# A change to a kernel

A Trainium2 kernel in raw Bass. Each change is traced through the code before it is run; then its result is given, and at the end why.

## The inputs

From the reference program:

~~~python
kernel_name = 'mk_prb_d4_jaxref_r8_c8f0d7'
~~~

The reference program's inputs, by name, type and shape:

~~~text
L0_attn_hidden_states: float32 [4, 1024, 256]
L0_attn_w_qkv: float32 [768, 256]
L0_attn_b_qkv: float32 [768]
L0_ffn_Wsh_up: float32 [2, 256, 128]
L0_ffn_Wsh_down: float32 [2, 128, 256]
L0_ffn_Wrt_up: float32 [16, 256, 128]
L0_ffn_Wrt_down: float32 [16, 128, 256]
L0_ffn_W_router: float32 [256, 16]
L1_attn_wq: float32 [256, 256]
L1_attn_wk: float32 [256, 256]
L1_attn_wv: float32 [256, 256]
L1_attn_wo: float32 [256, 256]
L1_attn_lq1: float32 [32]
L1_attn_lk1: float32 [32]
L1_attn_lq2: float32 [32]
L1_attn_lk2: float32 [32]
L1_ffn_gate_cp: float32 [2033]
L1_ffn_up_cp: float32 [2033]
L1_ffn_down_cp: float32 [2033]
L2_attn_norm1_w: float32 [256]
L2_attn_norm1_b: float32 [256]
L2_attn_norm2_w: float32 [256]
L2_attn_norm2_b: float32 [256]
L2_attn_time_decay: float32 [256]
L2_attn_time_faaaa: float32 [256]
L2_attn_Wr: float32 [256, 256]
L2_attn_Wk: float32 [256, 256]
L2_attn_Wv: float32 [256, 256]
L2_attn_Wo: float32 [256, 256]
L2_attn_time_mix_r: float32 [1, 1, 256]
L2_attn_time_mix_k: float32 [1, 1, 256]
L2_attn_time_mix_v: float32 [1, 1, 256]
L2_attn_Wcr: float32 [256, 256]
L2_attn_Wck: float32 [256, 768]
L2_attn_Wcv: float32 [768, 256]
L2_attn_cm_mix: float32 [1, 1, 256]
L2_ffn_w_gate_up: float32 [2048, 256]
L2_ffn_w_proj: float32 [256, 1024]
L3_attn_w_qkv: float32 [768, 256]
L3_attn_b_qkv: float32 [768]
L3_attn_w_out: float32 [256, 256]
L3_attn_b_out: float32 [256]
L3_ffn_gate_w: float32 [8, 256]
L3_ffn_w_up: float32 [704, 256]
L3_ffn_w_gate: float32 [704, 256]
L3_ffn_w_down: float32 [256, 704]
L3_ffn_up_A: float32 [8, 16, 256]
L3_ffn_up_B: float32 [8, 704, 16]
L3_ffn_gate_A: float32 [8, 16, 256]
L3_ffn_gate_B: float32 [8, 704, 16]
L3_ffn_down_A: float32 [8, 16, 704]
L3_ffn_down_B: float32 [8, 256, 16]
~~~

## The kernel

This version passes the check below. Parts that the changes do not touch are left out, as marked.

~~~python
import concourse.bass as bass
from concourse import mybir
from contextlib import ExitStack, contextmanager
import numpy as np
F32 = mybir.dt.float32
F16 = mybir.dt.float16
BF16 = mybir.dt.bfloat16
F32R = mybir.dt.float32r
U32 = mybir.dt.uint32
ALU = mybir.AluOpType
ACT = mybir.ActivationFunctionType
AX = mybir.AxisListType
RMAX = bass.bass_isa.ReduceOp.max
RADD = bass.bass_isa.ReduceOp.add
B, S, D = 4, 1024, 256
P = 128
H = P // 2
NT = S // P
KD = D // P
CH = 512
NC = S // CH
TC = CH // P
HD = 16
NM = 16
LN_EPS = 1e-5
RMS_EPS = 1.1920929e-07
# ... lines 27 to 32 stand in the diff
M3 = -(-H3 // P)
LAMBDA_INIT = 0.2
NSEG = 6
GROUP = 64
ARENA = 49584
QT = 256
# ... lines 39 to 44 stand in the diff
def stage(nc, *names, pool=False):
    with ExitStack() as ctx:
        sems = [ctx.enter_context(nc.semaphore(n)) for n in names]
        with nc.Block(no_gpsimd_drain=not pool) as block:
            yield (block, *sems)
        for s in sems:
            nc.sync.sem_clear(s)
        nc.all_engine_barrier(sem_only=True)
class Steps:
    def __init__(self, engine, sem):
        self.engine, self.sem, self.count = engine, sem, 0
    def __call__(self, instruction):
        self.count += 1
        instruction.then_inc(self.sem, 1)
        self.engine.wait_ge(self.sem, self.count)
# ... lines 60 to 64 left out
def tiles_of(dram):
    return dram.rearrange("b (t p) n -> p (b t) n", p=P)
def fetch_next(sp, m, src, batch):
    sp.sem_clear(m.x_in)
    for chunk_stored in m.stored:
        sp.sem_clear(chunk_stored)
    sp.dma_start(m.x[:, :, :], tiles_of(src)[:, bass.ds(batch * NT + NT, NT), :]).then_inc(m.x_in, 16)
def store_sums(sp, m, dst, batch, added):
    for t in range(0, NT, TC):
        sp.wait_ge(added, t + TC)
        sp.dma_start(tiles_of(dst)[:, bass.ds(batch * NT + t, TC), :], m.acc[:, t:t + TC, :]).then_inc(m.stored[t // TC], 16)
class Arena:
    def __init__(self, tensor, start=0):
        self.tensor, self.at = tensor, start
    def take(self, *dims, dtype=F32):
        n = int(np.prod(dims))
        words = n if dtype in (F32, F32R, U32) else -(-n // 2)
        ap = self.tensor[:, self.at:self.at + words]
        self.at += words
        assert self.at <= self.tensor.shape[1], self.at
# ... lines 85 to 103 stand in the diff
                nonlocal n
                pool.affine_select(out=out, in_=out, compare_op=compare, fill=fill, base=base, pattern=pattern,
                                   channel_multiplier=channel_multiplier).then_inc(selected, 1)
                n += 1
                pool.wait_ge(selected, n)
# ... lines 109 to 116 left out
            for last in (H - 1, P - 1):
                place(m.mask_row[:, 1, H:P], ALU.not_equal, 0.0, -last, [[0, H]])
                place(m.mask_row[:, 1, 0:H], ALU.not_equal, 1.0, -last, [[0, H]])
# ... lines 120 to 125 stand in the diff
            dve.wait_ge(selected, 1)
            dve.tensor_copy(m.ident_h[:, :], m.ident[:, :])
            dve.tensor_copy(m.ident_b[:, :], m.ident[:, :])
        @block.sync
        def _(sp):
            sp.dma_start(m.x[:, :, :], rows(io.x[0])).then_inc(m.x_in, 16)
            for c in range(NC):
                sp.dma_start(m.sums[B, c * CH:(c + 1) * CH, :], io.x[B, c * CH:(c + 1) * CH, :]).then_inc(m.stored[c], 16)
            n = 0
            for i, (cos, sin) in enumerate(((io.cos0, io.sin0), (io.cos3, io.sin3))):
# ... lines 136 to 141 stand in the diff
        @block.sync
        def _(sp):
            for i in range(0, len(early), 2):
                sp.dma_start(*early[i]).then_inc(early_in[i] if isinstance(early_in, list) else early_in, 16)
            if fetch is not None:
                sp.wait_ge(m.x_in, 16)
                sp.sem_clear(m.x_in)
                sp.dma_start(m.x[:, :, :], rows(fetch[0])).then_inc(m.x_in, 16)
            for dst, src in late[0::2]:
                sp.dma_start(dst, src).then_inc(late_in, 16)
        @block.scalar
        def _(act):
            for i in range(1, len(early), 2):
                act.dma_start(*early[i]).then_inc(early_in[i] if isinstance(early_in, list) else early_in, 16)
            for dst, src in late[1::2]:
                act.dma_start(dst, src).then_inc(late_in, 16)
class Normalisation:
    SEMAPHORES = ("src_in", "stats", "std_in", "std_done", "rstd_in", "normed", "tile_turned", "pair_stored")
    def __init__(self, m, src, dst, dst_t, sems, fetched=False, bias=None, scale_w=None, scale_b=None, after=None):
        self.m, self.src, self.dst, self.dst_t, self.fetched, self.bias = m, src, dst, dst_t, fetched, bias
        self.scale_w, self.scale_b = scale_w, scale_b
        self.after = after
        self.bank = 4 if after is None else 0
# ... lines 165 to 170 left out
    def vector(self, dve, weights=None):
# ... lines 172 to 193 left out
    def tensor(self, pe):
        for t in range(NT):
            pe.wait_ge(self.normed, t + 1)
            for k in range(KD):
                at = (2 * k + t % 2) * P
                last = pe.transpose(self.m.ps[:, self.bank + t // 2, at:at + P], self.dst[:, t, k * P:(k + 1) * P],
                                    self.m.ident[:, :])
            last.then_inc(self.turned, 1)
# ... lines 202 to 226 left out
        def _(dve):
            norm.vector(dve)
        @block.tensor
        def _(pe):
            norm.tensor(pe)
        @block.scalar
        def _(act):
            norm.scalar(act)
# ... lines 235 to 238 left out
        first = Normalisation(m, m.acc, f.xn, m.xn_t, sems[:n], fetched=True)
# ... lines 240 to 242 left out
        def _(dve):
            first.vector(dve)
            second.vector(dve)
        @block.tensor
        def _(pe):
            first.tensor(pe)
            second.tensor(pe)
        @block.scalar
        def _(act):
            first.scalar(act)
            second.scalar(act)
        @block.gpsimd
        def _(pool):
            pool.memset(f.h_t[:, :, 0:1], 0.0)
# ... lines 257 to 264 left out
    half = HD // 2
# ... lines 266 to 405 left out
class MaximumPass:
    SEMAPHORES = ("score_pair_in", "score_pair_out", "max_steps", "max_split", "max_rows_set_0", "max_rows_set_1")
    def __init__(self, m, a, sems):
        self.m, self.a, self.maps = m, a, 4
        self.pair_in, self.pair_out, self.steps, self.split_done, *self.rows_set = sems
        self.step_count = 0
        self.items, self.done = [], {}
# ... lines 413 to 423 left out
        self.banks, self.share = [], {}
    def share_out(self, slots, group):
        total = 0.0
        for key, number, banks in slots:
# ... lines 428 to 435 left out
    def tensor_item(self, pe, n):
# ... lines 437 to 441 left out
        before = [i for i in range(n) if self.banks[i] == self.banks[n]]
# ... lines 443 to 450 left out
        _, g, j, qt, c = self.items[n]
# ... lines 452 to 454 left out
        if diag:
            for i in range(2):
                for odd in range(2):
                    half = slice(H * odd, H * odd + H)
                    pe.matmul(out[:, odd, w - P + H * i:w - P + H * i + H], m.mask_row[half, i, :],
                              m.mask_col[half, i, half], start=(i == 0), stop=False, skip_group_check=True)
        for odd in range(2):
            half = slice(H * odd, H * odd + H)
# ... lines 463 to 465 left out
    def step(self, dve, instruction):
        self.step_count += 1
        instruction.then_inc(self.steps, 1)
        dve.wait_ge(self.steps, self.step_count)
    def tensor_share(self, pe, key):
        for n in self.share.get(key, ()):
            self.tensor_item(pe, n)
    def vector_share(self, dve, key):
        for n in self.share.get(key, ()):
            self.vector_item(dve, n)
    def vector_start(self, dve):
        self.step(dve, dve.memset(self.a.mp[:, :, :, :], NEG))
    def vector_item(self, dve, n):
        a, out = self.a, self.pair_banks(n)
        dve.wait_ge(self.pair_in, n + 1)
        if self.items[n][0] == "turn":
            g = self.items[n][1]
            if g >= 2:
                dve.wait_ge(self.rows_set[g % 2], 16 * self.maps * (g // 2))
# ... lines 485 to 487 left out
        _, g, j, qt, c = self.items[n]
        w = min(CH, (qt + 1) * P - c * CH)
        dve.reduce_max(a.mp[:, 2 * j:2 * j + 2, qt, c], out[:, :, 0:w], AX.X).then_inc(self.pair_out, 1)
        if n in self.done:
            dve.wait_ge(self.pair_out, n + 1)
            mt = a.mt[:, g % 2, :, :].rearrange("p t (h s) -> p h t s", s=2)
# ... lines 494 to 511 stand in the diff
    units = [(c, g, kt) for c in range(NC) for g in range(groups) for kt in range(TC * (c + 1))]
    n_units = len(units)
    last_of = [max(n for n, u in enumerate(units) if u[:2] == (c, g)) for c in range(NC) for g in range(groups)]
# ... lines 515 to 527 left out
    def on_diagonal(n):
        return units[n][2] // TC == units[n][0]
    def first_query(n):
        c, g, kt = units[n]
# ... lines 532 to 539 stand in the diff
                fetch_next(sp, m, fetch, batch)
            if store is not None:
                store_sums(sp, m, store, batch, added)
        @block.tensor
        def _(pe):
            def score(v):
# ... lines 546 to 549 left out
                if v >= 2:
                    pe.wait_ge(exped, v - 1)
                for odd in range(2):
                    half = slice(H * odd, H * odd + H)
# ... lines 554 to 573 left out
            def turn(t, half):
# ... lines 575 to 636 left out
        def _(dve):
            step = Steps(dve, steps)
            keep = m.tri[:, :].unsqueeze(1).broadcast_to([P, 2, P])
            def add(t):
                dve.wait_ge(projected, t + 1)
                dve.scalar_tensor_tensor(m.acc[:, t, :], m.ps[:, project_bank(t), D:2 * D], out_scale, m.acc[:, t, :],
                                         ALU.mult, ALU.add).then_inc(added, 1)
# ... lines 644 to 648 left out
            def give(t, half):
# ... lines 650 to 654 left out
                sums = m.ps[:, turn_bank(u), :].rearrange("p (h c) -> p h c", c=width)
# ... lines 656 to 667 left out
                else:
# ... lines 669 to 678 left out
                    dve.tensor_tensor(y, y, a.z[:, half, :], ALU.subtract).then_inc(given, 1)
# ... lines 680 to 685 left out
                    add(t)
            def keep_sums(unit):
                dve.wait_ge(summed, last_of[unit] + 1)
# ... lines 689 to 695 stand in the diff
                    if on_diagonal(n):
                        dve.wait_ge(exped, v + 1)
                        diag = a.p[:, v % ring, :, q0:q0 + P]
# ... lines 699 to 707 left out
def attention_memory(m, ar, heads, vd, groups, ring):
# ... lines 709 to 718 left out
        a.mp = ar.take(4, NT, 2)
# ... lines 720 to 722 left out
    base = ar.at
# ... lines 724 to 732 left out
    a.xn = pre.take(NT, D)
# ... lines 734 to 738 left out
    ar = Arena(data)
    f.inter = ar.take(3, CH)
    f.gate = ar.take(2, CH)
    ar = Arena(parts)
# ... lines 743 to 745 left out
def gated_ffn(nc, m, f, wg, wu, wd, rms, batch, store):
    ni = F1 // P
    units = NC * ni
    with stage(nc, "x_high", "x_low", "upped", "silued", "gated", "high", "low", "square_even", "square_odd", "summed",
# ... lines 750 to 759 left out
        def _(sp):
            store_sums(sp, m, store, batch, added)
# ... lines 762 to 894 left out
        if rms:
            @block.gpsimd
            def _(pool):
                for n in range(units):
# ... lines 899 to 908 left out
                        pool.wait_ge(square_odd, n // 2 + 1)
                    if i >= 1:
                        if i >= 2:
# ... lines 912 to 933 stand in the diff
        if part == 0:
            self.step = Steps(dve, self.steps)
            lg = m.ps[:, 1, 0:NT * E_RT].rearrange("p (t e) -> p t e", e=E_RT)
            dve.wait_ge(self.logits, 1)
            self.step(dve.reduce_max(mx, lg, AX.X))
            dve.tensor_tensor(f.prob[:, :, :], lg, spread(), ALU.subtract).then_inc(self.shifted, 1)
        step = self.step
        if part == 1:
            dve.wait_ge(self.exped, 1)
# ... lines 943 to 945 left out
            for t in range(NT):
                dve.max(f.top[:, t, :], f.prob[:, t, :]).then_inc(self.steps, 1)
            step.count += NT
        if part == 2:
            dve.wait_ge(self.steps, step.count)
            for t in range(NT):
                dve.max_index(f.idx[:, t, :], f.top[:, t, :], f.prob[:, t, :]).then_inc(self.steps, 1)
            step.count += NT
# ... lines 954 to 1050 stand in the diff
               pool=True) as \
            (block, windows_in, basis_in_0, basis_in_1, formed, steps, turned, stored, split):
        basis_in = (basis_in_0, basis_in_1)
        basis_gu = io.basis.rearrange("s (t p) n -> t p s n", p=P)
        basis_d = io.basis.rearrange("s (h p c) n -> h c p s n", p=P, c=4)
        tiles = [("gu", t) for t in range(nt)] + [("d", t) for t in range(nt)]
        units = []
        for n, (kind, t) in enumerate(tiles):
# ... lines 1059 to 1065 left out
        def _(sp):
            for i, win in enumerate((io.win_gate, io.win_up)):
                sp.dma_start(f.win[:, i, :, :], rows(win)).then_inc(windows_in, 16)
            for h in range(KD):
                sp.dma_start(f.win[:, 2, 4 * h:4 * h + 4, :],
                             io.win_down.rearrange("(h p c) s -> h p c s", p=P, c=4)[h]).then_inc(windows_in, 16)
# ... lines 1072 to 1103 left out
        def _(act):
            for i, (n, win, out) in enumerate(units):
                act.wait_ge(turned, i + 1)
                turned_w = m.ps[:, i % 2, 0:D].rearrange("p (k n) -> p k n", k=KD)
                if i >= 2:
                    act.wait_ge(split, i - 1)
                act.activation(out[0], turned_w, ACT.Copy).then_inc(stored, 1)
                act.activation(f.whole[:, i % 2, :, :], turned_w, ACT.Copy).then_inc(stored, 1)
        @block.gpsimd
        def _(pool):
            for i, (n, win, out) in enumerate(units):
                pool.wait_ge(stored, 2 * (i + 1))
                pool.tensor_tensor(out[1], f.whole[:, i % 2, :, :], out[0].bitcast(F32), ALU.subtract).then_inc(split, 1)
# ... lines 1117 to 1120 left out
        def _(sp):
            for i, src in enumerate((io.lq1, io.lk1, io.lq2, io.lk2)):
                sp.dma_start(f.lqk[:, i, :], src.partition_broadcast(P)).then_inc(lam_in, 16)
# ... lines 1124 to 1134 left out
        def _(act):
            act.wait_ge(dots, 1)
            act.activation(m.small[:, 2:4], m.small[:, 0:2], ACT.Exp).then_inc(exped, 1)
# ... lines 1138 to 1187 left out
        def _(act):
            for u in range(len(outs)):
                act.wait_ge(turned, u + 1)
                act.activation(outs[u], m.ps[:, u % 4, :].bitcast(BF16)[:, 0:4 * P].rearrange("p (i n) -> p i n", n=P),
                               ACT.Copy).then_inc(stored, 1)
# ... lines 1193 to 1195 left out
        def _(dve):
            dve.wait_ge(*weights)
            dve.tensor_scalar(w.omix[:, :, :], w.mix[:, :, :], -1.0, 1.0, ALU.mult, ALU.add)
        @block.scalar
        def _(act):
            act.wait_ge(*weights)
            act.activation(w.decay[:, :], w.td[:, :], ACT.Exp).then_inc(steps, 1)
            act.wait_ge(steps, 1)
            act.activation(w.decay[:, :], w.decay[:, :], ACT.Exp, scale=-1.0)
            act.activation(w.bonus[:, :], w.tf[:, :], ACT.Exp)
# ... lines 1206 to 1218 left out
        def _(sp):
            fetch_next(sp, m, fetch, batch)
# ... lines 1221 to 1364 left out
        def _(pool):
            pool.wait_ge(maxes, 1)
            pool.partition_all_reduce(f.red_all[:, 0:2], f.red[:, 0:2], P, RMAX).then_inc(maxes_all, 1)
            pool.wait_ge(sums, 1)
            pool.partition_all_reduce(f.red_all[:, 2:4], f.red[:, 2:4], P, RADD).then_inc(sums_all, 1)
# ... lines 1370 to 1404 left out
        units = NQ * M3
        tiles = QT // P
        slots = []
# ... lines 1408 to 1411 left out
        mp = MaximumPass(m, a, max_sems)
# ... lines 1413 to 1440 left out
                        mp.tensor_share(pe, ("first", n))
# ... lines 1442 to 1476 left out
                        mp.tensor_share(pe, ("down", q))
# ... lines 1478 to 1534 left out
            def add(q):
                mp.vector_share(dve, ("down", q))
                dve.wait_ge(downed, q + 1)
                for j in range(tiles):
                    t = q * tiles + j
                    dve.tensor_tensor(m.acc[:, t, :], m.acc[:, t, :], m.ps[:, 3, j * D:(j + 1) * D],
                                      ALU.add).then_inc(added, 1)
# ... lines 1542 to 1571 left out
        def _(sp):
            fetch_next(sp, m, fetch, batch)
            mp.sync_rows(sp)
def program(nc, io, out):
    with ExitStack() as ctx:
        def sb(name, shape, dt=F32):
            return ctx.enter_context(nc.sbuf_tensor(name, shape, dt))
        m = Memory()
        m.ps = ctx.enter_context(nc.psum_tensor("ps", [P, 8, CH], F32))
        m.x = sb("x_next", [P, NT, D])
        m.sums = nc.dram_tensor("sums", (B + 1, S, D), F32, kind="Internal").ap()
        m.x_in = ctx.enter_context(nc.semaphore("next_in"))
        m.stored = [ctx.enter_context(nc.semaphore(f"sums_stored_{c}")) for c in range(NC)]
        m.ident = sb("ident", [P, P])
        m.ident_h = sb("ident_h", [P, P], F16)
        m.ident_b = sb("ident_b", [P, P], BF16)
        m.mask_row = sb("mask_row", [P, 2, P], BF16)
# ... lines 1589 to 1594 stand in the diff
        m.sin = sb("sin", [P, 2, NT, HD])
# ... lines 1596 to 1602 stand in the diff
        early_done, late_done = 0, 0
        @contextmanager
        def place(name, words, dt=F32):
            with nc.sbuf_tensor(name, [P, words], dt) as tensor:
                yield tensor
        def start(arena):
            ar = Arena(arena)
            m.acc = ar.take(NT, D)
            m.xn_t = ar.take(KD, S)
            return ar
        with place("arena0", ARENA) as arena:
# ... lines 1614 to 1643 stand in the diff
            ar = start(arena)
            wqkv = ar.take(KD, 3 * D)
            wo = ar.take(KD, D)
            turn = (ar.take(2 * NM * HD), ar.take(2 * NM * HD))
# ... lines 1648 to 1675 left out
        rest = ARENA - fixed - split
        with place("arena2", fixed) as arena, place("weights2", split, F32R) as parts:
# ... lines 1678 to 1688 left out
            late = [(w.wr, rows(io.wr2)), (w.wk, rows(io.wk2)), (w.wv, rows(io.wv2)), (w.wo, rows(io.wo2)),
# ... lines 1690 to 1791 left out
            def _(sp):
                for chunk_stored in m.stored:
                    sp.wait_ge(chunk_stored, 16)
# ... lines 1795 to 1814 left out
def lay_out(v):
    v = {k: np.asarray(x) for k, x in v.items()}
    t = np.ascontiguousarray
    x = v["L0_attn_hidden_states"]
    o = {"x": np.concatenate([x, np.zeros_like(x[:1])])}
    h = np.arange(NM)[:, None] * 3 * HD + np.arange(HD)[None, :]
# ... lines 1821 to 1828 stand in the diff
    o["cos3"], o["sin3"] = rotation_tables(1.0, S)
    for n in "qkvo":
        o[f"w{n}1"] = t(v[f"L1_attn_w{n}"].T)
# ... lines 1832 to 1838 left out
    for n, key in (("mix_r", "time_mix_r"), ("mix_k", "time_mix_k"), ("mix_v", "time_mix_v"), ("mix_c", "cm_mix"),
                   ("td", "time_decay"), ("tf", "time_faaaa"), ("n1w", "norm1_w"), ("n1b", "norm1_b"),
                   ("n2w", "norm2_w"), ("n2b", "norm2_b")):
# ... lines 1842 to 1865 left out
def kernel(**inputs):
# ... lines 1867 to 1870 left out
    io = Memory()
    io.__dict__.update({n: nc.dram_tensor(n, a.shape, mybir.dt.from_np(a.dtype), kind="ExternalInput").ap()
# ... lines 1873 to 1877 left out
~~~

## The check

Each version is built for the chip and then run in the instruction-level simulator with its race detector on. The run must end, and the outputs must be finite and agree with the reference within bounds. A version can fail by a data race, a semaphore race, a deadlock, NaN or inf, wrong values, a read of memory that it has not written, or a refusal by the build. The simulator fills memory that was never written with NaN and refuses most reads of bytes that still belong to an earlier tile.

## Change 1, to the kernel above

~~~diff
--- before.py
+++ after.py
@@ -27,6 +27,8 @@
 NEG = -1.0e30
 KEEP = 3.0e38
 E_SH, E_RT, F0 = 2, 16, 128
+SLOT_TILES = 2 * NT + E_RT
+EXPERT = 2 * KD * F0
 F1 = 1024
 F2 = 768
 H3, E3, R3 = 704, 8, 16
@@ -39,6 +41,9 @@
 NQ = S // QT
 MIXED = M3 + 4
 M_ROW = 48
+LEAD = 2
+COMBINED = 15
+WAITING = 20
 class Memory:
     pass
 @contextmanager
@@ -85,19 +90,28 @@
         return view(ap if dtype == ap.dtype else ap.bitcast(dtype), *dims)
 def rows(dram, p=P):
     return dram.rearrange("(k p) n -> p k n", p=p)
-def setup_constants(nc, m, io):
-    with stage(nc, "cleared", "selected", "psum_cleared", "tables_in", pool=True) as (block, cleared, selected, psum_cleared, tables_in):
+def setup_constants(nc, m, f, io):
+    with stage(nc, "cleared", "selected", "psum_cleared", "tables_in", "zeroed", pool=True) as \
+            (block, cleared, selected, psum_cleared, tables_in, zeroed):
         @block.gpsimd
         def _(pool):
             pool.memset(m.ident[:, :], 0.0).then_inc(cleared, 1)
             pool.memset(m.mask_row[:, :, :], 0.0).then_inc(cleared, 1)
             pool.memset(m.mask_col[:, :, :], 0.0).then_inc(cleared, 1)
             pool.memset(m.tri[:, :], KEEP).then_inc(cleared, 1)
+            pool.memset(f.before[:, :], 1.0).then_inc(cleared, 1)
+            pool.memset(f.ones[:, :], 1.0)
+            pool.memset(f.zeros[:, :], 0.0).then_inc(zeroed, 1)
+            pool.iota(f.full_tiles[:, :, :], [[0, E_RT], [P, NT]], base=0, channel_multiplier=0,
+                      allow_small_or_imprecise_dtypes=True)
+            pool.iota(f.tile_number[:, :, :], [[1, SLOT_TILES], [0, E_RT]], base=0, channel_multiplier=0,
+                      allow_small_or_imprecise_dtypes=True)
             pool.memset(m.ones_col[:, :], 1.0)
+            pool.memset(m.ones_row[:, :], 1.0)
             pool.iota(m.iota16[:, :], [[1, 16]], base=0, channel_multiplier=0, allow_small_or_imprecise_dtypes=True)
             pool.iota(m.iota_x[:, :], [[1, E3], [0, R3]], base=0, channel_multiplier=0,
                       allow_small_or_imprecise_dtypes=True)
-            pool.wait_ge(cleared, 4)
+            pool.wait_ge(cleared, 5)
             pool.affine_select(out=m.ident[:, :], in_=m.ident[:, :], compare_op=ALU.not_equal, fill=1.0,
                                base=0, pattern=[[-1, P]], channel_multiplier=1).then_inc(selected, 1)
             def place(out, compare, fill, base, pattern, channel_multiplier=1):
@@ -120,6 +134,8 @@
                 place(m.mask_col[:, 1, :], ALU.not_equal, NEG, -last, [[0, P]])
             pool.affine_select(out=m.tri[:, :], in_=m.tri[:, :], compare_op=ALU.is_ge, fill=0.0,
                                base=0, pattern=[[1, P]], channel_multiplier=-1).then_inc(selected, 1)
+            pool.affine_select(out=f.before[:, :], in_=f.before[:, :], compare_op=ALU.is_ge, fill=0.0,
+                               base=-1, pattern=[[1, P]], channel_multiplier=-1).then_inc(selected, 1)
         @block.vector
         def _(dve):
             dve.memset(m.ps[:, :, :], 0.0).then_inc(psum_cleared, 1)
@@ -136,6 +152,9 @@
                 sp.dma_start(m.cos[:, i, :, :], rows(cos)).then_inc(tables_in, 16)
                 sp.dma_start(m.sin[:, i, :, :], rows(sin)).then_inc(tables_in, 16)
                 n += 2
+            sp.wait_ge(zeroed, 1)
+            sp.dma_start(m.slots_x.rearrange("(i p) d -> p i d", p=P),
+                         f.zeros[:, :].unsqueeze(1).broadcast_to([P, SLOT_TILES, D])).then_inc(m.slots_zeroed, 16)
             sp.wait_ge(tables_in, 16 * n)
 def load_weights(nc, m, early, early_in, late=(), late_in=None, fetch=None):
     with stage(nc) as (block,):
@@ -494,18 +513,23 @@
             self.step(dve, dve.tensor_reduce(a.mf[:, :, :], a.mp[:, :, :, :], AX.X, ALU.max, negate=True))
             self.step(dve, dve.tensor_copy(mt[:, :, :, 0], a.mf[:, :, :]))
             dve.tensor_tensor(mt[:, :, :, 1], a.mf[:, :, :], mt[:, :, :, 0], ALU.subtract).then_inc(self.split_done, 1)
-    def sync_rows(self, sp):
-        for n, item in enumerate(self.items):
-            if item[0] == "turn":
-                g = item[1]
+    def sync_share(self, sp, key):
+        for n in self.share.get(key, ()):
+            if self.items[n][0] == "turn":
+                g = self.items[n][1]
                 sp.wait_ge(self.pair_out, n + 1)
                 for h in range(self.maps):
                     r0 = M_ROW + 64 * (h % 2)
                     sp.dma_start(self.a.q[r0:r0 + 2, (g * self.maps + h) // 2, :],
                                  self.a.mrow[2 * h:2 * h + 2, g % 2, :]).then_inc(self.rows_set[g % 2], 16)
+    def sync_end(self, sp):
         for rows_set in self.rows_set:
             sp.wait_ge(rows_set, 16 * NM // 2)
-def attention(nc, m, a, maps, width, wout, out_scale, batch, fetch=None, store=None):
+    def sync_rows(self, sp):
+        for key in self.share:
+            self.sync_share(sp, key)
+        self.sync_end(sp)
+def attention(nc, m, a, maps, width, wout, out_scale, batch, fetch=None, store=None, routed=None):
     groups, pairs = NM // maps, maps // 2
     ring = a.p.shape[1]
     lag = 2
@@ -532,8 +556,18 @@
         return max(kt * P, c * CH) - c * CH
     diagonals = [sum(on_diagonal(i) for i in range(n)) for n in range(n_units + 1)]
     with stage(nc, "scored", "exped", "masked", "summed", "evac", "turned", "steps", "given", "y_turned", "y_stored",
-               "projected", "added") as \
+               "projected", "added", pool=routed is not None) as \
             (block, scored, exped, masked, summed, evac, turned, steps, given, y_turned, y_stored, projected, added):
+        if routed is not None:
+            @block.gpsimd
+            def _(pool):
+                for made_stored in m.made_stored:
+                    pool.wait_ge(made_stored, 16 * SLOT_TILES // 8)
+                for t in range(NT):
+                    for r in range(2):
+                        pool.indirect_dma_start(routed.back[:, r, t, :], None, m.slots_y[:, :],
+                                                bass.IndirectOffsetOnAxis(routed.slot[:, r, t:t + 1], 0)
+                                                ).then_inc(m.combined_in, 16)
         @block.sync
         def _(sp):
             if fetch is not None:
@@ -689,7 +723,15 @@
                 if unit >= places:
                     dve.wait_ge(turned, halves * TC)
                 dve.tensor_copy(a.o[:, unit % places, :], m.ps[:, unit % 2, :]).then_inc(evac, 1)
+            def combine(t):
+                for r in range(2):
+                    step(dve.scalar_tensor_tensor(m.acc[:, t, :], routed.back[:, r, t, :], routed.top[:, t, r:r + 1],
+                                                  m.acc[:, t, :], ALU.mult, ALU.add))
             for block in range(n_blocks + lag):
+                if routed is not None and block == COMBINED:
+                    dve.wait_ge(m.combined_in, 16 * 2 * NT)
+                if routed is not None and 0 <= block - COMBINED < NT:
+                    combine(block - COMBINED)
                 for v in range(2 * block, 2 * block + 2) if block < n_blocks else ():
                     n = v // pairs
                     q0 = first_query(n)
@@ -912,22 +954,38 @@
                             pool.wait_ge(summed, adds(n - 1))
                         pool.tensor_tensor(f.acc[:, c, :], f.acc[:, c, :], f.sq[:, n % 2, :], ALU.add).then_inc(summed, 1)
 class Routing:
-    SEMAPHORES = ("logits", "route_steps", "shifted", "exped")
-    PARTS = 4
+    SEMAPHORES = ("logits", "route_steps", "shifted", "exped", "chosen", "ranked", "tiles_known", "placed")
+    PARTS = 5
     def __init__(self, m, f, w_router, sems):
         self.m, self.f, self.w_router = m, f, w_router
-        self.logits, self.steps, self.shifted, self.exped = sems
-    def tensor(self, pe):
+        (self.logits, self.steps, self.shifted, self.exped, self.chosen, self.ranked, self.tiles_known,
+         self.placed) = sems
+    def tensor_logits(self, pe):
         m = self.m
         for t in range(NT):
             for k in range(KD):
                 last = pe.matmul(m.ps[:, 1, t * E_RT:(t + 1) * E_RT], m.xn_t[:, k, t * P:(t + 1) * P],
                                  self.w_router[:, k, :], start=(k == 0), stop=(k == KD - 1))
         last.then_inc(self.logits, 1)
+    def tensor_ranks(self, pe, bank):
+        m, f = self.m, self.f
+        self.bank = bank
+        pe.wait_ge(self.chosen, 1)
+        flat = f.chosen[:, :, :].rearrange("p t e -> p (t e)")
+        pe.matmul(m.ps[:, bank, 0:NT * E_RT], f.before[:, :], flat, start=True, stop=False, skip_group_check=True)
+        for t in range(NT - 1):
+            later = NT - 1 - t
+            pe.matmul(m.ps[:, bank, (t + 1) * E_RT:NT * E_RT].rearrange("p (t e) -> p t e", e=E_RT), f.ones[:, :],
+                      f.chosen[:, t, :].unsqueeze(1).broadcast_to([P, later, E_RT]), start=False,
+                      stop=(t == NT - 2), skip_group_check=True)
+        for t in range(NT):
+            last = pe.matmul(m.ps[:, bank, NT * E_RT:(NT + 1) * E_RT], f.ones[:, :], f.chosen[:, t, :],
+                             start=(t == 0), stop=(t == NT - 1), skip_group_check=True)
+        last.then_inc(self.ranked, 1)
     def scalar(self, act):
         act.wait_ge(self.shifted, 1)
         act.activation(self.f.prob[:, :, :], self.f.prob[:, :, :], ACT.Exp).then_inc(self.exped, 1)
-    def vector(self, dve, part):
+    def vector(self, dve, part, bank=None):
         m, f = self.m, self.f
         mx = m.small[:, 0:NT]
         spread = lambda: mx.unsqueeze(2).broadcast_to([P, NT, E_RT])
@@ -954,97 +1012,231 @@
             dve.wait_ge(self.steps, step.count)
             step(dve.tensor_copy(f.idxf[:, :, :], f.idx[:, :, :]))
         if part == 3:
-            for t in range(NT):
-                for r, out in enumerate((f.gate_w, f.prob)):
-                    dve.tensor_scalar(out[:, t, :], m.iota16[:, :], f.idxf[:, t, r:r + 1], f.top[:, t, r:r + 1],
-                                      ALU.is_equal, ALU.mult).then_inc(self.steps, 1)
-            step.count += 2 * NT
+            numbers = m.iota16[:, :].unsqueeze(1).broadcast_to([P, NT, E_RT])
+            for r in range(2):
+                dve.tensor_tensor(f.one_hot[:, r, :, :], numbers,
+                                  f.idxf[:, :, r:r + 1].broadcast_to([P, NT, E_RT]), ALU.is_equal).then_inc(self.steps, 1)
+            step.count += 2
             dve.wait_ge(self.steps, step.count)
-            step(dve.tensor_tensor(f.gate_w[:, :, :], f.gate_w[:, :, :], f.prob[:, :, :], ALU.add))
-def experts(nc, m, f, a, w_router, wup, wdown, weights, batch, fetch):
-    ne = E_SH + E_RT
-    units = NC * ne
+            dve.tensor_tensor(f.chosen[:, :, :], f.one_hot[:, 0, :, :], f.one_hot[:, 1, :, :],
+                              ALU.add).then_inc(self.chosen, 1)
+        if part == 4:
+            counts = m.ps[:, bank, NT * E_RT:(NT + 1) * E_RT]
+            ranks = m.ps[:, bank, 0:NT * E_RT].rearrange("p (t e) -> p t e", e=E_RT)
+            need, upto, first = (f.few[:, i, :] for i in range(3))
+            dve.wait_ge(self.ranked, 1)
+            step(dve.tensor_tensor(f.over[:, :, :], counts.unsqueeze(2).broadcast_to([P, E_RT, NT]),
+                                   f.full_tiles[:, :, :], ALU.is_gt))
+            step(dve.tensor_reduce(need, f.over[:, :, :], AX.X, ALU.add))
+            step(dve.tensor_tensor_scan(upto, m.ones_row[:, 0:E_RT], need, 0.0, ALU.mult, ALU.add))
+            step(dve.tensor_tensor(first, upto, need, ALU.subtract))
+            step(dve.scalar_tensor_tensor(f.place[:, :, :], first.unsqueeze(1).broadcast_to([P, NT, E_RT]), float(P),
+                                          ranks, ALU.mult, ALU.add))
+            for r in range(2):
+                dve.tensor_tensor(f.one_hot[:, r, :, :], f.one_hot[:, r, :, :], f.place[:, :, :],
+                                  ALU.mult).then_inc(self.steps, 1)
+            step.count += 2
+            dve.wait_ge(self.steps, step.count)
+            step(dve.tensor_reduce(f.pos[:, :, :], f.one_hot[:, :, :, :], AX.X, ALU.add))
+            dve.tensor_copy(f.slot[:, :, :], f.pos[:, :, :]).then_inc(self.placed, 1)
+            step(dve.tensor_tensor(f.ended[:, :, :], f.tile_number[:, :, :],
+                                   upto.unsqueeze(1).broadcast_to([P, SLOT_TILES, E_RT]), ALU.is_ge))
+            step(dve.tensor_reduce(f.tile_of[:, :], f.ended[:, :, :], AX.X, ALU.add))
+            step(dve.tensor_scalar(f.tile_of[:, :], f.tile_of[:, :], float(E_RT - 1), float(E_SH), ALU.min, ALU.add))
+            dve.tensor_copy(f.tile_weights[:, :], f.tile_of[:, :]).then_inc(self.tiles_known, 1)
+def experts(nc, m, f, a, w_router, w_all, w_dram, weights, batch, fetch):
+    pairs = SLOT_TILES // 2
+    groups = pairs // 2
     n_max = len(MaximumPass.SEMAPHORES)
-    with stage(nc, "upped", "gelued", "downed", "added", *MaximumPass.SEMAPHORES, *Routing.SEMAPHORES) as \
-            (block, upped, gelued, downed, added, *sems):
+    with stage(nc, "upped", "gelued", "downed", "added", "scattered", "slots_in_0", "slots_in_1", "slots_in_2",
+               "slots_in_3", "weights_in_0", "weights_in_1", "weights_in_2", "weights_in_3", "turned", "turn_kept", "tile_upped", "tile_gelued", "tile_downed", "kept",
+               *MaximumPass.SEMAPHORES, *Routing.SEMAPHORES, pool=True) as \
+            (block, upped, gelued, downed, added, scattered, slots_in_0, slots_in_1, slots_in_2, slots_in_3,
+             weights_in_0, weights_in_1, weights_in_2, weights_in_3, turned,
+             turn_kept, tile_upped, tile_gelued, tile_downed, kept, *sems):
+        weights_in = (weights_in_0, weights_in_1, weights_in_2, weights_in_3)
+        slots_in = (slots_in_0, slots_in_1, slots_in_2, slots_in_3)
         mp = MaximumPass(m, a, sems[:n_max])
         routing = Routing(m, f, w_router, sems[n_max:])
-        lightly = Routing.PARTS
-        per_step = len(mp.items) / (units - lightly)
-        mp.share_out([((n, i), per_step / 2, (4, 6)) for n in range(lightly, units) for i in range(2)], 2)
-        def product(n, j):
+        ahead = [(("route", i), LEAD, (4, 6)) for i in range(Routing.PARTS)] + [(("scatter",), WAITING, (4, 6))]
+        rest = len(mp.items) - LEAD * Routing.PARTS - WAITING
+        mp.share_out(ahead + [(("tiles", i), rest / (pairs + 2), (4, 6)) for i in range(pairs + 2)], 2)
+        def product(j):
             return m.ps[:, 2 + j // 2, (j % 2) * D:(j % 2 + 1) * D]
+        def slots_of(dram, g):
+            return dram[g * 4 * P:(g + 1) * 4 * P, :].rearrange("(i p) d -> p i d", p=P)
         @block.tensor
         def _(pe):
-            def down(n, j):
-                c, e = divmod(n, ne)
-                if j == 0:
-                    pe.wait_ge(gelued, n + 1)
-                u = n * TC + j
-                if j % 2 == 0 and n >= 1:
-                    pe.wait_ge(added, u - TC + 2)
-                last = pe.matmul(product(n, j), f.mid[:, n % 3, j * P:(j + 1) * P], wdown[:, e, :],
-                                 start=True, stop=True)
-                if j % 2 == 1:
+            def up(c, e):
+                if c >= 1:
+                    pe.wait_ge(gelued, E_SH * (c - 1) + e + 1)
+                elif e == 1:
+                    pe.wait_ge(routing.shifted, 1)
+                for k in range(KD):
+                    last = pe.matmul(m.ps[:, e, :], w_all[:, e * EXPERT + k * F0:e * EXPERT + (k + 1) * F0],
+                                     m.xn_t[:, k, c * CH:(c + 1) * CH], start=(k == 0), stop=(k == KD - 1))
+                last.then_inc(upped, 1)
+            def down(c):
+                pe.wait_ge(gelued, E_SH * (c + 1))
+                for j in range(TC):
+                    if j % 2 == 0 and c >= 1:
+                        pe.wait_ge(added, TC * (c - 1) + j + 2)
+                    for e in range(E_SH):
+                        last = pe.matmul(product(j), f.mid[:, E_SH * c + e, j * P:(j + 1) * P],
+                                         w_all[:, e * EXPERT + KD * F0:(e + 1) * EXPERT], start=(e == 0),
+                                         stop=(e == E_SH - 1))
                     last.then_inc(downed, 1)
-            routing.tensor(pe)
+            def tile_turn(i):
+                g = i // 2
+                pe.wait_ge(slots_in[g % 4], 16 * (g // 4 + 1))
+                if i >= 1:
+                    pe.wait_ge(turn_kept, i)
+                for half in range(2):
+                    for k in range(KD):
+                        last = pe.transpose(m.ps[:, 0, (2 * k + half) * P:(2 * k + half + 1) * P],
+                                            f.slots[:, g % 4, 2 * (i % 2) + half, k * P:(k + 1) * P], m.ident[:, :])
+                last.then_inc(turned, 1)
+            def tile_up_products(i):
+                pe.wait_ge(weights_in[i % 4], 32 * (i // 4 + 1))
+                pe.wait_ge(turn_kept, i + 1)
+                if i >= 1:
+                    pe.wait_ge(tile_gelued, i)
+                for half in range(2):
+                    for k in range(KD):
+                        last = pe.matmul(m.ps[:, 1, half * P:(half + 1) * P], f.w_tile[:, i % 4, half, k * F0:(k + 1) * F0],
+                                         f.slots_t[:, i % 2, k, half * P:(half + 1) * P], start=(k == 0),
+                                         stop=(k == KD - 1))
+                last.then_inc(tile_upped, 1)
+            def tile_down(i):
+                pe.wait_ge(tile_gelued, i + 1)
+                if i >= 2:
+                    pe.wait_ge(kept, i - 1)
+                for half in range(2):
+                    last = pe.matmul(m.ps[:, 2 + i % 2, half * D:(half + 1) * D], f.tile_mid[:, i % 2, half * P:(half + 1) * P],
+                                     f.w_tile[:, i % 4, half, KD * F0:EXPERT], start=True, stop=True)
+                last.then_inc(tile_downed, 1)
+            routing.tensor_logits(pe)
             pe.wait_ge(*weights)
-            for n in range(units + 1):
-                if n < units:
-                    c, e = divmod(n, ne)
-                    if n == 1:
-                        pe.wait_ge(routing.shifted, 1)
-                    if n >= 2:
-                        pe.wait_ge(gelued, n - 1)
-                    for k in range(KD):
-                        last = pe.matmul(m.ps[:, n % 2, :], wup[:, e, k, :], m.xn_t[:, k, c * CH:(c + 1) * CH],
-                                         start=(k == 0), stop=(k == KD - 1))
-                    last.then_inc(upped, 1)
-                    mp.tensor_share(pe, (n, 0))
-                for j in range(TC):
-                    if j == TC // 2:
-                        mp.tensor_share(pe, (n, 1))
-                    if n >= 1:
-                        down(n - 1, j)
+            up(0, 0)
+            mp.tensor_share(pe, ("route", 0))
+            up(0, 1)
+            mp.tensor_share(pe, ("route", 1))
+            up(1, 0)
+            up(1, 1)
+            down(0)
+            mp.tensor_share(pe, ("route", 2))
+            down(1)
+            mp.tensor_share(pe, ("route", 3))
+            routing.tensor_ranks(pe, 0)
+            mp.tensor_share(pe, ("route", 4))
+            mp.tensor_share(pe, ("scatter",))
+            pe.wait_ge(added, NT)
+            for i in range(pairs + 2):
+                if i < pairs:
+                    tile_turn(i)
+                if 1 <= i <= pairs:
+                    tile_up_products(i - 1)
+                mp.tensor_share(pe, ("tiles", i))
+                if i >= 2:
+                    tile_down(i - 2)
         @block.scalar
         def _(act):
-            for n in range(units):
-                act.wait_ge(upped, n + 1)
-                if n >= 3:
-                    act.wait_ge(downed, TC // 2 * (n - 2))
-                act.activation(f.mid[:, n % 3, :], m.ps[:, n % 2, :], ACT.Gelu).then_inc(gelued, 1)
-                if n == 0:
-                    routing.scalar(act)
+            def gelu(c, e):
+                act.wait_ge(upped, E_SH * c + e + 1)
+                act.activation(f.mid[:, E_SH * c + e, :], m.ps[:, e, :], ACT.Gelu).then_inc(gelued, 1)
+            gelu(0, 0)
+            routing.scalar(act)
+            gelu(0, 1)
+            gelu(1, 0)
+            gelu(1, 1)
+            for i in range(pairs + 2):
+                if i < pairs:
+                    act.wait_ge(turned, i + 1)
+                    if i >= 2:
+                        act.wait_ge(tile_upped, i - 1)
+                    act.activation(f.slots_t[:, i % 2, :, :], m.ps[:, 0, :].rearrange("p (k n) -> p k n", k=KD),
+                                   ACT.Copy).then_inc(turn_kept, 1)
+                if 1 <= i <= pairs:
+                    act.wait_ge(tile_upped, i)
+                    if i >= 3:
+                        act.wait_ge(tile_downed, i - 2)
+                    act.activation(f.tile_mid[:, (i - 1) % 2, :], m.ps[:, 1, 0:2 * P],
+                                   ACT.Gelu).then_inc(tile_gelued, 1)
+                if i >= 2:
+                    n = i - 2
+                    g = n // 2
+                    act.wait_ge(tile_downed, n + 1)
+                    if g >= 2 and n % 2 == 0:
+                        act.wait_ge(m.made_stored[g % 2], 16 * (g // 2))
+                    act.activation(f.made[:, g % 2, 2 * (n % 2):2 * (n % 2) + 2, :].rearrange("p i d -> p (i d)"),
+                                   m.ps[:, 2 + n % 2, :], ACT.Copy).then_inc(kept, 1)
         @block.vector
         def _(dve):
-            def add(n, j):
-                c, e = divmod(n, ne)
-                u = n * TC + j
-                t = c * TC + j
-                dve.wait_ge(downed, u // 2 + 1)
-                if e >= 1:
-                    dve.wait_ge(added, u - TC + 1)
-                out = product(n, j)
-                if e < E_SH:
-                    dve.tensor_tensor(m.acc[:, t, :], out, m.acc[:, t, :], ALU.add).then_inc(added, 1)
-                else:
-                    dve.scalar_tensor_tensor(m.acc[:, t, :], out, f.gate_w[:, t, e - E_SH:e - E_SH + 1],
-                                             m.acc[:, t, :], ALU.mult, ALU.add).then_inc(added, 1)
+            def add(c):
+                for j in range(TC):
+                    t = c * TC + j
+                    dve.wait_ge(downed, 2 * (t // 2) + 2)
+                    dve.tensor_tensor(m.acc[:, t, :], product(j), m.acc[:, t, :], ALU.add).then_inc(added, 1)
             mp.vector_start(dve)
             routing.vector(dve, 0)
-            for n in range(units + 1):
-                if 1 <= n < Routing.PARTS:
-                    routing.vector(dve, n)
-                mp.vector_share(dve, (n, 0))
-                for j in range(TC):
-                    if j == TC // 2:
-                        mp.vector_share(dve, (n, 1))
-                    if n >= 1:
-                        add(n - 1, j)
+            mp.vector_share(dve, ("route", 0))
+            routing.vector(dve, 1)
+            mp.vector_share(dve, ("route", 1))
+            routing.vector(dve, 2)
+            add(0)
+            mp.vector_share(dve, ("route", 2))
+            routing.vector(dve, 3)
+            add(1)
+            mp.vector_share(dve, ("route", 3))
+            routing.vector(dve, 4, 0)
+            mp.vector_share(dve, ("route", 4))
+            mp.vector_share(dve, ("scatter",))
+            for i in range(pairs + 2):
+                mp.vector_share(dve, ("tiles", i))
+        @block.gpsimd
+        def _(pool):
+            pool.wait_ge(m.slots_zeroed, 16)
+            pool.wait_ge(routing.placed, 1)
+            for r in range(2):
+                for t in range(NT):
+                    pool.indirect_dma_start(m.slots_x[:, :], bass.IndirectOffsetOnAxis(f.slot[:, r, t:t + 1], 0),
+                                            a.xn[:, t, :], None).then_inc(scattered, 16)
         @block.sync
         def _(sp):
+            def fetch_slots(g):
+                sp.dma_start(f.slots[:, g % 4, :, :], slots_of(m.slots_x, g)).then_inc(slots_in[g % 4], 16)
+            def fetch_weights(i):
+                for half in range(2):
+                    e = sp.value_load(f.tile_weights[0:1, 2 * i + half:2 * i + half + 1], min_val=E_SH,
+                                      max_val=E_SH + E_RT - 1)
+                    sp.dma_start(f.w_tile[:, i % 4, half, :],
+                                 w_dram[bass.ds(e, 1), :, :].rearrange("a p n -> p (a n)")).then_inc(weights_in[i % 4], 16)
             fetch_next(sp, m, fetch, batch)
-            mp.sync_rows(sp)
+            for made_stored in m.made_stored:
+                sp.sem_clear(made_stored)
+            sp.sem_clear(m.combined_in)
+            for part in range(Routing.PARTS):
+                mp.sync_share(sp, ("route", part))
+            sp.wait_ge(routing.tiles_known, 1)
+            for i in range(4):
+                fetch_weights(i)
+            mp.sync_share(sp, ("scatter",))
+            sp.wait_ge(scattered, 16 * 2 * NT)
+            for g in range(4):
+                fetch_slots(g)
+            for i in range(pairs + 2):
+                if i % 2 == 1 and i // 2 + 4 < groups:
+                    sp.wait_ge(turned, i + 1)
+                    fetch_slots(i // 2 + 4)
+                if i >= 2 and i + 2 < pairs:
+                    sp.wait_ge(tile_downed, i - 1)
+                    fetch_weights(i + 2)
+                mp.sync_share(sp, ("tiles", i))
+                if i >= 3 and i % 2 == 1:
+                    g = (i - 2) // 2
+                    sp.wait_ge(kept, 2 * (g + 1))
+                    sp.dma_start(slots_of(m.slots_y, g), f.made[:, g % 2, :, :]).then_inc(m.made_stored[g % 2], 16)
+            mp.sync_end(sp)
 def spline_weights(nc, m, f, io, wg, wu, wd):
     nt = F1 // P
     with stage(nc, "windows_in", "basis_in_0", "basis_in_1", "formed", "steps", "turned", "stored", "split",
@@ -1589,6 +1781,7 @@
         m.mask_col = sb("mask_col", [P, 2, P], BF16)
         m.tri = sb("tri", [P, P], BF16)
         m.ones_col = sb("ones_col", [P, 1])
+        m.ones_row = sb("ones_row", [P, E_RT])
         m.iota16 = sb("iota16", [P, E_RT])
         m.iota_x = sb("iota_x", [P, P])
         m.cos = sb("cos", [P, 2, NT, HD])
@@ -1596,7 +1789,11 @@
         m.small = sb("small", [P, 8 * NM])
         m.norm = sb("norm", [P, 2, 11 * NT])
         m.lam = sb("lam", [P, 1])
-        setup_constants(nc, m, io)
+        m.slots_x = nc.dram_tensor("slots_x", (SLOT_TILES * P, D), F32, kind="Internal").ap()
+        m.slots_y = nc.dram_tensor("slots_y", (SLOT_TILES * P, D), F32, kind="Internal").ap()
+        m.slots_zeroed = ctx.enter_context(nc.semaphore("slots_zeroed"))
+        m.made_stored = [ctx.enter_context(nc.semaphore(f"made_stored_{i}")) for i in range(2)]
+        m.combined_in = ctx.enter_context(nc.semaphore("combined_in"))
         late_in = ctx.enter_context(nc.semaphore("late_in"))
         early_in = ctx.enter_context(nc.semaphore("early_in"))
         raw_in = [ctx.enter_context(nc.semaphore(f"raw_in_{i}")) for i in range(3)]
@@ -1614,30 +1811,51 @@
             ar = start(arena)
             wqkv = ar.take(KD, 3 * D)
             bqkv = ar.take(3 * D)
-            wup = ar.take(E_SH + E_RT, KD, F0)
-            wdown = ar.take(E_SH + E_RT, D)
+            f = Memory()
+            w_all = ar.take(E_SH * EXPERT)
+            f.w_tile = ar.take(4, 2, EXPERT)
             wroute = ar.take(KD, E_RT)
+            f.before = ar.take(P, dtype=BF16)
+            f.ones = ar.take(P, dtype=BF16)
+            f.full_tiles = ar.take(E_RT, NT)
+            f.tile_number = ar.take(SLOT_TILES, E_RT)
+            f.top = ar.take(NT, 8)
+            f.slot = ar.take(2, NT, dtype=U32)
+            f.back = ar.take(2, NT, D)
+            f.made = ar.take(2, 4, D)
+            f.zeros = f.back[:, 0, 0, :]
+            xn = ar.take(NT, D)
+            setup_constants(nc, m, f, io)
             early = [(wqkv, rows(io.w_qkv0)), (bqkv, io.b_qkv0.partition_broadcast(P)), (wroute, rows(io.w_router0))]
-            late = [*[(wup[:, :, k, :], io.w_up0[:, k * P:(k + 1) * P, :].rearrange("e p n -> p e n"))
-                      for k in range(KD)],
-                    (wdown, io.w_down0.rearrange("e p n -> p e n"))]
+            late = [(w_all.rearrange("p (e n) -> p e n", n=EXPERT), io.w_experts0[0:E_SH].rearrange("e p n -> p e n"))]
             load_weights(nc, m, early, early_in, late, late_in)
             early_done += 16 * len(early)
             late_done += 16 * len(late)
-            base = ar.at
             a = attention_memory(m, ar, NM, HD, NM // 4, 8)
-            f = Memory()
+            a.xn = xn
             ar = Arena(arena, a.free)
             f.prob = ar.take(NT, E_RT)
-            f.gate_w = ar.take(NT, E_RT)
-            f.top = ar.take(NT, 8)
             f.idx = ar.take(NT, 8, dtype=U32)
             f.idxf = ar.take(NT, 8)
-            f.mid = ar.take(3, CH)
+            f.one_hot = ar.take(2, NT, E_RT)
+            f.chosen = ar.take(NT, E_RT, dtype=BF16)
+            f.few = ar.take(3, E_RT)
+            f.over = ar.take(E_RT, NT)
+            f.place = ar.take(NT, E_RT)
+            f.pos = ar.take(2, NT)
+            f.ended = ar.take(SLOT_TILES, E_RT)
+            f.tile_of = ar.take(SLOT_TILES)
+            f.tile_weights = ar.take(SLOT_TILES, dtype=U32)
+            at = ar.at
+            f.mid = ar.take(E_SH * NC, CH)
+            ar = Arena(arena, at)
+            f.slots = ar.take(4, 4, D)
+            f.slots_t = ar.take(2, KD, 2 * P)
+            f.tile_mid = ar.take(2, 2 * P)
             with nc.Fori(0, B) as b:
                 attention_operands(nc, m, a, None, wqkv, bqkv, 0, False, NM, HD, (early_in, early_done))
-                experts(nc, m, f, a, wroute, wup, wdown, (late_in, late_done), b, io.x)
-                attention(nc, m, a, 4, 32, None, 1.0, b, store=m.sums)
+                experts(nc, m, f, a, wroute, w_all, io.w_experts0, (late_in, late_done), b, io.x)
+                attention(nc, m, a, 4, 32, None, 1.0, b, store=m.sums, routed=f)
         fixed, split = 2 * NT * D + 3 * KD * D + KD * D + 4 * NM * HD, 6 * KD * F1
         rest = ARENA - fixed - split
         with place("arena1", fixed) as arena, place("weight_parts1", split, F32R) as parts:
@@ -1821,8 +2039,9 @@
     order = np.concatenate([(h + j * HD).ravel() for j in range(3)])
     o["w_qkv0"] = t(v["L0_attn_w_qkv"][order].T)
     o["b_qkv0"] = t(v["L0_attn_b_qkv"][order])
-    o["w_up0"] = np.concatenate([v["L0_ffn_Wsh_up"], v["L0_ffn_Wrt_up"]])
-    o["w_down0"] = np.concatenate([v["L0_ffn_Wsh_down"], v["L0_ffn_Wrt_down"]])
+    ups = np.concatenate([v["L0_ffn_Wsh_up"], v["L0_ffn_Wrt_up"]]).reshape(E_SH + E_RT, KD, P, F0)
+    downs = np.concatenate([v["L0_ffn_Wsh_down"], v["L0_ffn_Wrt_down"]])
+    o["w_experts0"] = np.concatenate([ups[:, 0], ups[:, 1], downs], axis=2)
     o["w_router0"] = v["L0_ffn_W_router"]
     o["cos0"], o["sin0"] = rotation_tables(1.0, S)
     o["cos1"], o["sin1"] = (np.tile(np.repeat(x, 2, axis=0).ravel(), 2) for x in rotation_tables(-1.0, NM // 2))
~~~

### Trace

1. Inventory of the hunks.
- Constants: `SLOT_TILES` = 2·8+16 = 32, `EXPERT` = 2·2·128 = 512, `LEAD`, `COMBINED`, `WAITING`.
- `setup_constants`: new memsets, iotas and a select into `f.before`, `f.ones`, `f.zeros`, `f.full_tiles`, `f.tile_number`, `m.ones_row`; `cleared` 4→5; a zeroing DMA into `m.slots_x`.
- `MaximumPass`: `sync_rows` is split into `sync_share` and `sync_end`.
- `attention`: Pool gathers from `m.slots_y`; DVE `combine`.
- `Routing`: ranks in bank 0, slot numbers, tile numbers.
- `experts`: shared experts densely, then 32 slot tiles in 16 pairs, banks 0–3, 33 stage semaphores.
- `program` and `lay_out`: arena, DRAM buffers, `w_experts0`.

2. Setup. `cleared` gets five increments: `ident`, `mask_row`, `mask_col`, `tri`, `before`. The wait is for 5. The select on `before` keeps 1 where -1 - p + j >= 0, that is p < j. `f.zeros` increments `zeroed` before SP reads it. It aliases `f.back[:, 0, 0, :]`, first overwritten by the gather in `attention`. Can the zeroing DMA still be reading then? Pool's `wait_ge(m.slots_zeroed, 16)` in `experts` comes earlier, so no. `m.ones_row` and `f.ones` carry no increment, but the stage ends with a Pool drain and a barrier.

3. Weights. `ups` is (18, 2, 128, 128), `downs` (18, 128, 256); concatenated on axis 2 they give 512 columns. `k * F0` selects the up half for k, `KD * F0:EXPERT` the down matrix. Shapes agree with the matmuls.

4. Ranks in bank 0. Columns 0–127 get one `start=True` matmul, then seven `start=False` ones adding each earlier tile's counts. Then columns 128–143 use `start=(t == 0)`. The Trainium skill's PSUM page says such a start clears the bank's bits, not its data. Does that destroy the ranks? Their group is finished, so the data stays. The counts' later matmuls find their own bits set and add.

5. Slot numbers. `need` counts thresholds 0, 128, …, 896 below the count, which is ceil(count/128). The scan gives `upto`, and `first = upto - need`. The place is 128·first + rank, unique per token and choice. At most 16+15 = 31 tiles are used of 32, so indices stay below 4096. `ended` summed gives the tile's expert, clipped to 15, plus 2. A tail tile computes expert 17 on zero or old finite rows that nothing gathers.

6. Same-engine ordering in part 4. Each dependent DVE operation goes through `step`, or a pair of increments with `step.count += 2` and a wait. `f.pos` is stepped before the copy to `f.slot`, and `tile_of` before `tile_weights`. Part 3 waits on both one-hots before `chosen`. Part 4 overwrites one-hot after `ranked`, which follows `chosen`. PSUM inputs are one per instruction: `counts` in one, `ranks` in another.

7. Shared experts. `up(0, 1)` writes bank 1 where the logits lie, after `shifted`. `up(1, e)` waits `gelued` e+1. `down(1)` at j=0 waits `added` 2, at j=2 waits 4. `add` for t=0 waits `downed` 2, so both halves of bank 2 are complete before DVE reads it. `tensor_ranks` overwrites bank 0 after `down(1)` waited `gelued` 4. No bank is shared in time.

8. Is bank 0 still being read by part 4 when `tile_turn(0)` writes it? `added` NT precedes part 4, so that wait alone does not protect it. However `tile_turn(0)` also waits `slots_in[0]`. That DMA is issued after `scattered` 256, whose DMAs follow `placed`, which follows the last read of `ranks`. Ordered. The same chain protects `f.mid`, which aliases `f.slots`, since `ranked` follows all down matmuls.

9. Tile pipeline, i = 0, 1, 6, 17.
- i=0: PE turns pair 0; ACT copies, `turn_kept` 1.
- i=1: turn 1 waits `turn_kept` 1; up 0 waits `weights_in[0]` 32 and `turn_kept` 1; ACT makes `tile_gelued` 1.
- i=6: turn 6, up 5 (`tile_gelued` 5), down 4 (`tile_gelued` 5, `kept` 3). ACT waits `tile_upped` 5 for `slots_t[0]`, `tile_downed` 4 for `tile_mid[1]`, then `made_stored[0]` 16, which SP's store at i=3 supplies.
- i=17: down 15, `kept` 16; SP waits 16 and stores group 7.

Each ACT wait of iteration i on PE is met by PE in iteration i or earlier. PE's waits on ACT ask only for ACT's earlier iterations. No cycle appears here.

10. SP. `fetch_weights(4)` at i=2 waits `tile_downed` 1, the last user of slot 0; the last trip is i=13, pair 15. Each weight semaphore receives 32 per use and the next use follows its full wait. `fetch_slots(4)` at i=1 waits `turned` 2, both pairs of group 0. Does SP's `tile_downed` wait before `sync_share` block a "turn" item DVE needs? The retained loops suggest about 25 items per group, so a turn for g waits on rows two groups back, about 50 items earlier. A tile share holds roughly four, so those rows belong to earlier shares. `share_out` is partly left out, so the exact split is not verified.

11. Cleared semaphores. SP clears `made_stored` at stage start while ACT waits on it in that stage. Could ACT pass on the old value? ACT reaches that wait only after `turned`, through `slots_in`, from DMAs SP issued after the clear. The previous batch's total of 4·16 = 64 was waited by Pool, as `16 * SLOT_TILES // 8`. `combined_in` is cleared two stages after DVE's wait for 256.

12. DRAM. Scatter follows `slots_zeroed`; SP loads after all 16 scatters landed (256, the complete total). The gathers follow both full store totals. Indices within a scatter are unique, which the Trainium skill's DMA page requires. Different scatters touch disjoint rows, so unordered completion does no harm. Whether the detector takes an indirect write as its real rows is not shown.

13. `combine`. `f.back`, `f.top` and `f.slot` lie before `attention_memory`, so the probability ring does not overwrite them. Units: 16 for c=0, 32 for c=1, two pair-steps each. With two steps per block, c=0 ends in block 15. Combines of t=0..3 run in blocks 15–18. Could chunk 0 be stored before `combine(3)`? `store_sums` waits `added` 4; the final c=0 sums appear about block 17 given `lag = 2`, then four turns and gives must follow. The give schedule is left out; four gives all inside block 17 would be needed to break it. Combines of 4–7 end at block 22, long before chunk 1. Every combine is stepped, so a later DVE add to `m.acc` sees it.

14. Space and operands. The arena before `attention_memory` is 20592 of 49584 words; the rest depends on omitted takes, so the total cannot be formed. `a.xn` gets its own region and outlives the scatter. `value_load` on SP reads `tile_weights` after `tiles_known`, with 32 loads; register handling is not visible. About 33 stage semaphores are under the 256 on the core, of which some are reserved.

15. No fault is established by the printed lines. The riskiest new access is `tile_turn(0)` into bank 0, closed by `wait_ge(slots_in[g % 4], ...)` through `placed`. The remaining doubts are the omitted give schedule against `COMBINED`, the arena total and indirect writes under the detector. The forecast is a pass.

Verdict before the run: it passes the check (chance of passing: 73 in 100).

### Result

The version failed with a semaphore race.

~~~text
SemaphoreRace: Pool (I-2661) drains, which waits for semaphore $142 scattered to reach 512, the software DGE's count for the DMAs it queued on it, but the semaphore is at 256 after being decremented or cleared without a dma_reset: on hardware Pool is still waiting (dma_reset the semaphore before clearing it).
~~~

## Trying a fix

The message says that Pool's drain waits for `scattered` to reach 512, while it stands at 256. In `experts`, Pool queues 2·8 `indirect_dma_start` calls, each adding 16, so one batch brings 256. `stage` then runs `nc.sync.sem_clear(s)`, which leaves the software DGE's own count at 256. In the second batch of `nc.Fori(0, B)` that count becomes 512, but the semaphore again climbs only to 256. The added `then_inc(scattered, 16)` on Pool DMAs set this off, since `pool=True` asks for the drain. A repair can reset the count once the DMAs have drained and before the clear; the end of `stage` is one such place. `m.combined_in` has the same slip: its 16 gathers bring 256 per batch and SP clears it without a reset, so Pool takes over that clear.

~~~diff
--- before.py
+++ after.py
@@ -54,5 +54,9 @@
             yield (block, *sems)
         for s in sems:
-            nc.sync.sem_clear(s)
+            if pool:
+                nc.gpsimd.dma_reset(range(s.num, s.num + 1))
+                nc.gpsimd.sem_clear(s)
+            else:
+                nc.sync.sem_clear(s)
         nc.all_engine_barrier(sem_only=True)
 class Steps:
@@ -1196,4 +1200,6 @@
         @block.gpsimd
         def _(pool):
+            pool.dma_reset(range(m.combined_in.num, m.combined_in.num + 1))
+            pool.sem_clear(m.combined_in)
             pool.wait_ge(m.slots_zeroed, 16)
             pool.wait_ge(routing.placed, 1)
@@ -1215,5 +1221,4 @@
             for made_stored in m.made_stored:
                 sp.sem_clear(made_stored)
-            sp.sem_clear(m.combined_in)
             for part in range(Routing.PARTS):
                 mp.sync_share(sp, ("route", part))
~~~

Each count kept by the software DGE returns to zero with its semaphore, so every batch should drain at 256. Pool resets and clears in its own order, after the block and before the stage's barrier; `combined_in` is cleared a stage before its next gathers. The reset is given a range of one semaphore number, and `num` as the name of that number is not shown in a printed line. A later batch may also show a fault that this one hid, such as the give schedule against `COMBINED`. Chance of passing: 57 in 100.

The patched version passed the check.

The run confirms that resetting the software DGE's count before the two patched clears ends the race. The patched version was not run on a chip. The patch cures the fault and gives up no printed overlap. It is broader than needed: in every `pool=True` stage Pool also resets semaphores such as `cleared`, on which it queues no DMA. The `m.combined_in` hunk was not tested alone, so its need is not proven.

## Why change 1 failed

The rule comes from the message: Pool's drain waits on the software DGE's own running count of the DMAs queued on a semaphore, and a clear or a decrement without `dma_reset` does not restart that count.

Before the change, the printed `experts` had no Pool block and no `pool=True`. Its stage semaphores took no Pool DMA, so a bare clear left no such count behind. The clears of `m.x_in` and `m.stored` go with DMAs issued from SP and were never under the rule.

By the message, Pool on hardware would still be waiting, so a chip would hang; that was not run. The Trainium skill's DMA page asks for a dedicated semaphore that is 0 at its first DMA use.

The trace in hindsight. What step 11 says of the clears holds, but it stops short. For `sp.sem_clear(m.combined_in)` it gives only the order after DVE's wait, and does not ask what else counts these DMAs. They are issued from Pool, unlike the SP-issued ones on `m.x_in` and `m.made_stored`.

No step looked at the clears at the end of `stage`, which take in `scattered`. The printed code shows every piece of the pattern: Pool's `.then_inc(scattered, 16)`, `pool=True`, `nc.sync.sem_clear(s)`, and `nc.Fori(0, B)` around it. The rule that makes it a fault is stated only in the message. Step 12 counted the total for one batch and did not run a second one.

Step 2 used the Pool drain for ordering in the setup stage, and that stands, but no step asked what the drain at the end of `experts` waits for. The false step is 15: its forecast of a pass was wrong, and its list of remaining doubts does not name this semaphore. The doubt about `COMBINED` did not turn into a failure: the patched version passed with those lines unchanged.

To carry over. When a change adds DMAs issued from Pool on a semaphore that is used again, as in a loop, follow that semaphore through every clear or decrement, the stage's own clear included. Then compare its value at the next Pool drain that waits for such DMAs with the software DGE's cumulative count, which a clear alone does not restart.
